# Aggregation stage: the per-edge attention weights for the Vector multiply are staged in PSUM

A Trainium2 kernel in raw Bass, reviewed for correctness before it was run.

## The reference

~~~python
import numpy as np
import jax
import jax.numpy as jnp
def _softmax(x, axis=-1):
    return jax.nn.softmax(x, axis=axis)
def _gelu(x):
    return jax.nn.gelu(x, approximate=True)
def _silu(x):
    return jax.nn.silu(x)
def _sigmoid(x):
    return jax.nn.sigmoid(x)
def _layernorm(x, axis=-1, eps=1e-05):
    m = jnp.mean(x, axis=axis, keepdims=True)
    v = jnp.var(x, axis=axis, keepdims=True)
    return (x - m) / jnp.sqrt(v + eps)
def _scatter_add(tgt, idx, src, axis=0):
    return tgt.at[idx].add(src)
def _segment_sum(src, seg, n):
    return jax.ops.segment_sum(src, seg, n)
kernel_name = 'mk_gnn_resnorm_d1_gnn_r8_62e729'
def setup_inputs(seed: int=0):
    np.random.seed(seed)
    _w = jnp.asarray
    def _rec_inputs():
        import jax
        import jax.numpy as jnp
        _gk = jax.random.key(seed)
        x = 7.22e-05 + 1 * jax.random.normal(jax.random.fold_in(_gk, 1), (6250, 256), jnp.float32)
        src = jax.random.randint(jax.random.fold_in(_gk, 2), (200000,), 0, 6250, jnp.int32)
        dst = jnp.minimum((6250 * jax.random.uniform(jax.random.fold_in(_gk, 3), (200000,)) ** 2.0).astype(jnp.int32), 49999)
        _o = jnp.argsort(dst, stable=True)
        src = src[_o]
        dst = dst[_o]
        edge_attr_5 = jax.random.uniform(jax.random.fold_in(_gk, 11), (200000, 5), jnp.float32, 0.0, 99.9996)
        node_type_19 = jax.random.randint(jax.random.fold_in(_gk, 13), (6250,), 0, 19, jnp.int32)
        return (x, src, dst, edge_attr_5, node_type_19)
    x, src, dst, edge_attr_5, node_type_19 = _rec_inputs()
    def _L0_gnn_setup():
        import jax, jax.numpy as jnp
        import numpy as np
        N = 4096
        E = 16384
        IN = 256
        OUT = 256
        TD = 32
        H = 4
        T = 19
        PROJ = OUT - 2 * TD
        DK = (OUT - TD) // H
        SQRT_DK = float(np.sqrt(DK))
        LN_EPS = 1e-05
        def time_emb(t, w, b):
            return jnp.cos(jnp.log(t + 1.0)[:, None] * w[None, :] + b[None, :])
        def typed_linear(x, W, b, node_type):
            out = jnp.zeros((x.shape[0], W.shape[2]), x.dtype)
            for t in range(W.shape[0]):
                out = jnp.where((node_type == t)[:, None], x @ W[t] + b[t], out)
            return out
        def seg_softmax(att, idx, n):
            m = jax.ops.segment_max(att, idx, num_segments=n)
            e = jnp.exp(att - m[idx])
            s = jax.ops.segment_sum(e, idx, num_segments=n)
            return e / (s[idx] + 1e-16)
        key = jax.random.key(seed)
        ks = jax.random.split(key, 8)
        x = jax.random.normal(ks[0], (N, IN), jnp.float32)
        node_type = jax.random.randint(ks[1], (N,), 0, T, jnp.int32)
        edge_index = jax.random.randint(ks[2], (2, E), 0, N, jnp.int32)
        times = jax.random.uniform(ks[3], (E, 3), jnp.float32, 0.0, 100.0)
        edge_attr = jnp.concatenate([times, node_type[edge_index[0]][:, None].astype(jnp.float32), node_type[edge_index[1]][:, None].astype(jnp.float32)], axis=1)
        s = 0.02
        Wk = jax.random.normal(ks[4], (T, IN, PROJ), jnp.float32) * s
        Wq = jax.random.normal(ks[5], (T, IN, PROJ), jnp.float32) * s
        Wv = jax.random.normal(ks[6], (T, IN, PROJ), jnp.float32) * s
        bk = jnp.zeros((T, PROJ), jnp.float32)
        bq = jnp.zeros((T, PROJ), jnp.float32)
        bv = jnp.zeros((T, PROJ), jnp.float32)
        Wa = jax.random.normal(ks[7], (T, 2 * OUT, IN), jnp.float32) * s
        ba = jnp.zeros((T, IN), jnp.float32)
        gamma = jnp.ones((T, IN), jnp.float32)
        beta = jnp.zeros((T, IN), jnp.float32)
        w_time = jnp.asarray(1.0 / 10 ** np.linspace(0, 1.5, TD), jnp.float32)
        b_time = jnp.zeros((TD,), jnp.float32)
        return dict(x=x, node_type=node_type, edge_index=edge_index, edge_attr=edge_attr, Wk=Wk, bk=bk, Wq=Wq, bq=bq, Wv=Wv, bv=bv, Wa=Wa, ba=ba, gamma=gamma, beta=beta, w_time=w_time, b_time=b_time)
    _L0_gnn_all = _L0_gnn_setup()
    _L0_gnn_in = {k: v for k, v in _L0_gnn_all.items() if k in ('Wk', 'bk', 'Wq', 'bq', 'Wv', 'bv', 'Wa', 'ba', 'gamma', 'beta', 'w_time', 'b_time')}
    del _L0_gnn_all
    return {'x': x, 'src': src, 'dst': dst, 'edge_attr_5': edge_attr_5, 'node_type_19': node_type_19, 'L0_gnn_Wk': _L0_gnn_in['Wk'], 'L0_gnn_bk': _L0_gnn_in['bk'], 'L0_gnn_Wq': _L0_gnn_in['Wq'], 'L0_gnn_bq': _L0_gnn_in['bq'], 'L0_gnn_Wv': _L0_gnn_in['Wv'], 'L0_gnn_bv': _L0_gnn_in['bv'], 'L0_gnn_Wa': _L0_gnn_in['Wa'], 'L0_gnn_ba': _L0_gnn_in['ba'], 'L0_gnn_gamma': _L0_gnn_in['gamma'], 'L0_gnn_beta': _L0_gnn_in['beta'], 'L0_gnn_w_time': _L0_gnn_in['w_time'], 'L0_gnn_b_time': _L0_gnn_in['b_time']}
def reference(x, src, dst, edge_attr_5, node_type_19, L0_gnn_Wk, L0_gnn_bk, L0_gnn_Wq, L0_gnn_bq, L0_gnn_Wv, L0_gnn_bv, L0_gnn_Wa, L0_gnn_ba, L0_gnn_gamma, L0_gnn_beta, L0_gnn_w_time, L0_gnn_b_time):
    import jax
    import jax.numpy as jnp
    def _L0_gnn_ref(x, node_type, edge_index, edge_attr, Wk, bk, Wq, bq, Wv, bv, Wa, ba, gamma, beta, w_time, b_time):
        import jax, jax.numpy as jnp
        import numpy as np
        N = 4096
        E = 16384
        IN = 256
        OUT = 256
        TD = 32
        H = 4
        T = 19
        PROJ = OUT - 2 * TD
        DK = (OUT - TD) // H
        SQRT_DK = float(np.sqrt(DK))
        LN_EPS = 1e-05
        def time_emb(t, w, b):
            return jnp.cos(jnp.log(t + 1.0)[:, None] * w[None, :] + b[None, :])
        def typed_linear(x, W, b, node_type):
            out = jnp.zeros((x.shape[0], W.shape[2]), x.dtype)
            for t in range(W.shape[0]):
                out = jnp.where((node_type == t)[:, None], x @ W[t] + b[t], out)
            return out
        def seg_softmax(att, idx, n):
            m = jax.ops.segment_max(att, idx, num_segments=n)
            e = jnp.exp(att - m[idx])
            s = jax.ops.segment_sum(e, idx, num_segments=n)
            return e / (s[idx] + 1e-16)
        row, col = (edge_index[0], edge_index[1])
        n = x.shape[0]
        K = typed_linear(x, Wk, bk, node_type)
        Q = typed_linear(x, Wq, bq, node_type)
        V = typed_linear(x, Wv, bv, node_type)
        e0 = time_emb(edge_attr[:, 0], w_time, b_time)
        e1 = time_emb(edge_attr[:, 1], w_time, b_time)
        e2 = time_emb(edge_attr[:, 2], w_time, b_time)
        def edge_msgs(Kn, Qn, Vn, ek, eq):
            k = jnp.concatenate([Kn, ek], axis=1).reshape(-1, H, DK)
            q = jnp.concatenate([Qn, eq], axis=1).reshape(-1, H, DK)
            att = jnp.einsum('ehd,ed->eh', k, q.sum(axis=1)) / SQRT_DK
            v = jnp.concatenate([Vn, ek], axis=1).reshape(-1, H, DK)
            return (att, v)
        att, v = edge_msgs(K[row], Q[col], V[row], e1, e2)
        att_i, v_i = edge_msgs(K[col], Q[row], V[col], e2, e1)
        att = seg_softmax(att, col, n)
        att_i = seg_softmax(att_i, row, n)
        res = (v * att[:, :, None]).reshape(-1, H * DK)
        res = jnp.concatenate([res, e0], axis=1)
        res_i = (v_i * att_i[:, :, None]).reshape(-1, H * DK)
        res_i = jnp.concatenate([res_i, e0], axis=1)
        agg = jax.ops.segment_sum(res, col, num_segments=n) + jax.ops.segment_sum(res_i, row, num_segments=n)
        h = jnp.concatenate([agg, agg], axis=1)
        o = typed_linear(h, Wa, ba, node_type)
        y = o + x
        mu = y.mean(axis=-1, keepdims=True)
        var = y.var(axis=-1, keepdims=True)
        yn = (y - mu) / jnp.sqrt(var + LN_EPS)
        return yn * gamma[node_type] + beta[node_type]
    edge_index = jnp.stack([src, dst])
    x = _layernorm(x + _L0_gnn_ref(x, node_type_19, edge_index, edge_attr_5, L0_gnn_Wk, L0_gnn_bk, L0_gnn_Wq, L0_gnn_bq, L0_gnn_Wv, L0_gnn_bv, L0_gnn_Wa, L0_gnn_ba, L0_gnn_gamma, L0_gnn_beta, L0_gnn_w_time, L0_gnn_b_time), axis=-1)
    return x
_drawn_inputs = setup_inputs
def setup_inputs(seed=0):
    import zlib
    import numpy as np
    out = dict(_drawn_inputs(seed))
    spreads = {'L0_gnn_bk': (0.0, 0.8),
     'L0_gnn_bq': (0.0, 0.8),
     'L0_gnn_bv': (0.0, 0.8),
     'L0_gnn_ba': (0.0, 0.8),
     'L0_gnn_gamma': (1.0, 0.2),
     'L0_gnn_beta': (0.0, 0.1),
     'L0_gnn_b_time': (0.0, 0.1)}
    factors = {'L0_gnn_Wk': 8.0, 'L0_gnn_Wq': 8.0, 'L0_gnn_Wv': 8.0}
    for name, (base, spread) in spreads.items():
        noise = np.random.default_rng([zlib.crc32(name.encode()), seed]).standard_normal(out[name].shape)
        drawn = base * np.exp(spread * noise) if base else spread * noise
        out[name] = jnp.asarray(drawn.astype(out[name].dtype))
    for name, factor in factors.items():
        out[name] = (out[name] * factor).astype(out[name].dtype)
    return out
~~~

## The kernel before

This version passed the check below.

Parts that the change does not touch are left out, as marked.

~~~python
import math
from contextlib import ExitStack
import numpy as np
import concourse.bass as bass
from concourse import mybir
F32 = mybir.dt.float32
BF16 = mybir.dt.bfloat16
F16 = mybir.dt.float16
I32 = mybir.dt.int32
ALU = mybir.AluOpType
ACT = mybir.ActivationFunctionType
AX = mybir.AxisListType.X
P = 128
MAGIC = 12582912.0
LOW = -1.0e38
PAD_LO = 128.0
LN_EPS = 1e-05
class Sizes:
    def __init__(self, x, dst, Wk, Wa, w_time):
        self.N, self.IN = x.shape
        self.E = dst.shape[0]
        self.T, _, self.PROJ = Wk.shape
# ... lines 23 to 61 left out
def chain(eng, sem, base=0):
# ... lines 63 to 67 left out
    return link, n
def bc(ap, axis, count):
    shape = list(ap.shape)
    shape.insert(axis, count)
    return ap.unsqueeze(axis).broadcast_to(shape)
class Scope:
# ... lines 74 to 76 left out
    def sb(self, name, shape, dt=F32):
        return self.ctx.enter_context(self.nc.sbuf_tensor(f"{self.tag}_{name}", shape, dt))
    def pb(self, name, shape=(P, 512), dt=F32):
        return self.ctx.enter_context(self.nc.psum_tensor(f"{self.tag}_{name}", list(shape), dt))
    def sem(self, name):
        self.held.append(self.nc.alloc_semaphore(f"{self.tag}_{name}"))
# ... lines 83 to 112 left out
def projection_weights(nc, k, S, w, Wk, bk, Wq, bq, Wv, bv):
    KO = S.KW + S.DK
    for c in range(S.KC):
        r = slice(c * P, (c + 1) * P)
        nc.scalar.dma_start(w.Wqr[:, c, :, :], Wq[:, r, :].rearrange("t p n -> p t n")).then_inc(w.s_w, 16)
        nc.scalar.dma_start(w.W[:, c, :, 0:S.PROJ], Wv[:, r, :].rearrange("t p n -> p t n")).then_inc(w.s_w, 16)
        nc.scalar.dma_start(w.W[:, c, :, KO:S.TW], Wk[:, r, :].rearrange("t p n -> p t n")).then_inc(w.s_w, 16)
    nc.scalar.dma_start(w.bias[:, :, 0:S.PROJ], bc(bv, 0, P)).then_inc(w.s_w, 16)
    nc.scalar.dma_start(w.bias[:, :, KO:S.TW], bc(bk, 0, P)).then_inc(w.s_w, 16)
    nc.scalar.dma_start(w.bqr[:], bc(bq, 0, P)).then_inc(w.s_w, 16)
def group_nodes(nc, k, S, ntype, slots, w, *params):
    T, NO, CN, NTT, N = S.T, S.NO, S.CN, S.NTT, S.N
    RN = N - CN * P
    per = 512 // NO
    parts = [(t, min(t + per, T)) for t in range(0, T, per)]
    with ExitStack() as ctx:
# ... lines 129 to 149 left out
        NIN = 16 * ((CN > 0) + (RN > 0))
# ... lines 151 to 189 left out
        def _(dve):
# ... lines 191 to 195 left out
            link(nc.vector.tensor_scalar(inval[:], ty[:], float(T), float(1 << 20), ALU.is_ge, ALU.mult))
            nc.vector.tensor_tensor(one[:], bc(ty[:], 1, T), bc(k.ramp[:, 0:T], 2, NO), ALU.is_equal).then_inc(s_one, 1)
            dve.wait_ge(s_sum, 1)
            for n, (a, b) in enumerate(parts):
# ... lines 200 to 241 left out
def project(nc, k, S, x, w, table, joint):
    H, DK, PROJ, T, KC, B, NBT, N, IN = S.H, S.DK, S.PROJ, S.T, S.KC, S.B, S.NBT, S.N, S.IN
    TAIL = PROJ - (H - 1) * DK
    WN, QO = S.TW, S.KW
    RB = 4
    RK = 3
    with ExitStack() as ctx:
# ... lines 249 to 261 left out
        def _(sp):
            sp.dma_start(joint[:, S.OUT:], x).then_inc(s_x, 16)
            for h in range(RK):
                sp.wait_ge(s_sc[h], 16 * B * ((NBT + RK - 1 - h) // RK))
            sp.wait_ge(s_x, 16)
        @block.gpsimd
        def _(pool):
# ... lines 269 to 292 left out
        def _(pe):
# ... lines 294 to 305 left out
            for n in range(NBT):
# ... lines 307 to 309 left out
                for j in range(B):
# ... lines 311 to 314 left out
                    for c in range(KC):
                        last = nc.tensor.matmul(pP[j][:, 0:WN], xT[n % 2][:, j, c * P:(c + 1) * P],
                                                W[:].rearrange("p c t n -> p c (t n)")[:, c, bass.ds(types[j] * WN, WN)],
                                                start=(c == 0), stop=(c == KC - 1))
                    last.then_inc(s_p, 1)
        @block.scalar
        def _(act):
            for n in range(NBT):
                for j in range(2):
                    act.wait_ge(s_xT, 2 * n + j + 1)
                    if n >= 2:
                        act.wait_ge(s_p, (n - 1) * B)
                    nc.scalar.activation(xT[n % 2][:, 2 * j:2 * j + 2, :], pT[n % 2][j][:], ACT.Copy).then_inc(s_xTc, 1)
        @block.vector
        def _(dve):
            link, _ = chain(dve, s_dve)
            dve.wait_ge(s_w, 16 * (3 * KC + 3))
            for to, of in ((W, Wqr), (bias, bqr)):
                lead = [slice(None)] * (len(of.shape) - 1)
# ... lines 334 to 344 left out
            for n in range(NBT):
# ... lines 346 to 348 left out
                for j in range(B):
                    dve.wait_ge(s_p, n * B + j + 1)
                    nc.vector.tensor_tensor(kv[n % RK][:, j, :], pP[j][:, 0:WN], flat[:, bass.ds(types[j] * WN, WN)], ALU.add).then_inc(s_kv, 1)
def one_hots(nc, S, k, oh_lo, oh_hi, piece, ramp_hi, par, col):
# ... lines 353 to 356 left out
def sort_edges(nc, k, S, src, dst, edge_attr, recs, otile1, bys):
    CT, SG, NO = S.CT, S.SG, S.NO
# ... lines 359 to 374 left out
def count_owners(nc, k, S, src, dst, edge_attr, recs, otile1, tails, own, piece, inval, ln, ramp_hi, oh_lo, oh_hi, tri, sel, block4, base):
    CT, CE, REST, SG, NO, NT = S.CT, S.CE, S.REST, S.SG, S.NO, S.NT
    NG = CT // SG
    LN = S.LN
    TC = -(-NT // 4)
    assert TC <= 512
    with ExitStack() as ctx:
# ... lines 382 to 440 left out
        def _(dve):
# ... lines 442 to 458 left out
            with dve.Fori(0, NG // 2) as i:
                for par in range(2):
                    dve.wait_ge(s_h, 2 * i + par)
                    one_hots(nc, S, k, oh_lo, oh_hi, piece, ramp_hi, par, (2 * i + par) * SG).then_inc(s_oh, 1)
            dve.wait_ge(s_h, NG + 1)
            for d in range(2):
# ... lines 465 to 491 left out
        def _(pe):
# ... lines 493 to 495 left out
            with pe.Fori(0, NG // 2) as i:
                for par in range(2):
                    pe.wait_ge(s_oh, 2 * i + par + 1)
                    for d in range(2):
                        for t in range(SG):
# ... lines 501 to 512 left out
def place_edges(nc, k, S, recs, bys, tails, own, piece, inval, ln, ramp_hi, oh_lo, oh_hi, tri, sel, block4, base):
    CT, SG, NO, NT, REC, LN = S.CT, S.SG, S.NO, S.NT, S.REC, S.LN
    NG = CT // SG
    U = 4
    LO = LN * NO
    with ExitStack() as ctx:
# ... lines 519 to 547 left out
        def _(sp):
            rows_of = bys.rearrange("(p c) f -> p c f", p=P)
            sp.wait_ge(s_none, 2)
            sp.dma_start(rows_of[:, NT - S.FREE:NT, :], bc(none[:], 1, S.FREE)).then_inc(s_clear, 16)
            for o in range(0, NO, 7):
                n = min(7, NO - o)
# ... lines 554 to 556 left out
                for i, c in enumerate(at):
                    sp.wait_ge(s_clear, 16 * (o + i + 1))
                    sp.dma_start(rows_of[:, bass.ds(c, 2), :], bc(none[:], 1, 2)).then_inc(s_clear, 16)
            sp.wait_ge(s_clear, 16 * (NO + 1))
        @block.scalar
        def _(act):
            def stage(g, par):
                nc.scalar.activation(own_g[:, par], own[:, :, bass.ds(g * SG, SG)], ACT.Copy)
                nc.scalar.activation(piece_g[:, par, 0:4 * SG].rearrange("p (d a t) -> p d a t", d=2, a=2), piece[:, :, :, bass.ds(g * SG, SG)], ACT.Copy).then_inc(s_stage, 1)
            def transposed(n, u):
                act.wait_ge(s_tps, n + 1)
                nc.scalar.activation(t_lo[:, u % 2], pT[:], ACT.Copy).then_inc(s_tlo, 1)
            def counters(d, n):
                act.wait_ge(s_cnt[d], n + 1)
                nc.scalar.activation(whole[:, d, :], pC[d][:, 0:LO], ACT.Copy, scale=1.0 / 512, bias=MAGIC).then_inc(s_whole, 1)
                act.wait_ge(s_whole, 2 * n + d + 1)
                nc.scalar.activation(cur[:, d, 0, :], whole[:, d, :], ACT.Copy, scale=128.0, bias=-128.0 * MAGIC).then_inc(s_cur[d], 1)
            act.wait_ge(s_addr, 1)
            stage(0, 0)
# ... lines 576 to 578 left out
            def body(g, par, i, more):
# ... lines 580 to 585 left out
                nc.scalar.activation(rec[:, par, :, S.LO], piece[:, 0, 0, bass.ds(g * SG, SG)], ACT.Copy)
                nc.scalar.activation(rec[:, par, :, S.SRC], own[:, 1, bass.ds(g * SG, SG)], ACT.Copy).then_inc(s_rec, 1)
                for u in range(U):
                    if u < U - 1:
# ... lines 590 to 595 left out
        def _(pe):
# ... lines 597 to 600 left out
            def transposes(g, par, u):
                pe.wait_ge(s_oh, g + 1)
                pe.wait_ge(s_tlo, U * g + u)
                for t in range(LN):
# ... lines 605 to 647 left out
        def _(dve):
# ... lines 649 to 654 left out
            PER = 5
            def owner_rows(g, par):
                dve.wait_ge(s_rowp, g + 1)
                nc.vector.tensor_tensor(rows[:, par], bc(pR[0:64, 0, :], 1, 4), block4[:], ALU.mult).then_inc(s_rows, 1)
            def low_parts(d, n):
                dve.wait_ge(s_cur[d], n + 1)
                nc.vector.scalar_tensor_tensor(out=cur[:, d, 1, :], in0=pC[d][:, 0:LO], scalar=0.25, in1=cur[:, d, 0, :],
                                               op0=ALU.mult, op1=ALU.subtract).then_inc(s_low[d], 1)
            one_hots(nc, S, k, oh_lo, oh_hi, piece, ramp_hi, 0, 0).then_inc(s_oh, 1)
            owner_rows(0, 0)
            for d in range(2):
                low_parts(d, 0)
            def body(g, par, i, more):
                link, n_link = chain(dve, s_link, g * PER)
                for u in range(U):
# ... lines 670 to 678 left out
                    if u == 1 and more:
                        dve.wait_ge(s_cnt[1], 2 * g + 1)
                        one_hots(nc, S, k, oh_lo, oh_hi, piece, ramp_hi, 1 - par, (g + 1) * SG).then_inc(s_oh, 1)
                    if u == 2 and more:
                        owner_rows(g + 1, 1 - par)
# ... lines 684 to 715 left out
def angle_table(nc, k, S, s, w_time, b_time, blk):
    G, TD, REC = S.G, S.TD, S.REC
# ... lines 718 to 723 left out
    def _(sp):
        sp.dma_start(wb[:, 0:TD], w_time.unsqueeze(0)).then_inc(s_w, 16)
        sp.dma_start(wb[:, TD:2 * TD], b_time.unsqueeze(0)).then_inc(s_w, 16)
        sp.wait_ge(s_blk, 1)
        for t in range(G):
            r = t * REC
            for word, col in ((0, 1), (1, 2), (2, 0)):
                sp.dma_start(blk[r + word:r + word + 1, t * F3 + col * TD:t * F3 + (col + 1) * TD], wb[:, 0:TD]).then_inc(s_w, 16)
            sp.dma_start(blk[r + S.ONE:r + S.ONE + 1, t * F3:(t + 1) * F3], bq[:]).then_inc(s_w, 16)
        sp.wait_ge(s_w, 32 + 64 * G)
    @block.vector
    def _(dve):
        link, _ = chain(dve, s_dve)
        link(nc.vector.memset(blk[:], 0.0))
        dve.wait_ge(s_w, 32)
        link(nc.vector.tensor_scalar(wb[:, 0:2 * TD], wb[:, 0:2 * TD], 1.0 / (2 * math.pi), None, ALU.mult))
        nc.vector.tensor_scalar(bq[:].rearrange("p (a b) -> p a b", a=3), bc(wb[:, TD:2 * TD], 1, 3), 0.25, None, ALU.add).then_inc(s_blk, 1)
def ring(j, size):
    return j % size
def turn_of(i, j, size, period):
    return (period // size) * i + j // size
def exchange(nc, k, S, w_time, b_time, table, recs, spill, mid, runs, bys):
    NT, G, DK, PROJ, TD, H, NO, N, RC, REC = S.NT, S.G, S.DK, S.PROJ, S.TD, S.H, S.NO, S.N, S.RC, S.REC
    NS = NT // G
    GW = 2 * PROJ + DK
    KE = PROJ + TD
    VK = 2 * PROJ
    QT = DK - TD
    F3 = 3 * TD
    HG = G // 2
    XT = HG * F3
    RW = TD + S.TW + TD
    RQ = TD + S.KW
    R = 3
    PER = 12
    TAIL = NS - NS // PER * PER
    NOW = S.NOW
    assert TAIL >= 4
    with ExitStack() as ctx:
# ... lines 763 to 792 left out
        NTAB = 16 * 3 * (1 + (NO > 1))
# ... lines 794 to 858 left out
        def _(act):
            def lows(n, i, j):
                q = ring(j, 4)
                act.wait_ge(s_rec[q], 16 * (turn_of(i, j, 4, PER) + 1))
                act.wait_ge(s_oh, n - 1 if not isinstance(n, int) else max(n - 1, 0))
                nc.scalar.activation(lob[ring(j, 2)][:], rec[q][:, :, S.LO], ACT.Copy).then_inc(s_lob, 1)
            def sources(n, i, j):
                q = ring(j, R)
                act.wait_ge(s_row[q], 16 * G * turn_of(i, j, R, PER))
                nc.scalar.activation(of[q][:], rec[ring(j, 4)][:, :, S.SRC], ACT.Copy).then_inc(s_of, 1)
            def owners(n, i, j):
                h, q, r = ring(j, 2), ring(j, 4), ring(j, R)
# ... lines 871 to 874 left out
                nc.scalar.activation(pb[r][:, :, S.SC + H:S.SC + H + 1], rec[q][:, :, S.SRC:S.SRC + 1], ACT.Copy)
                nc.scalar.activation(at[h][:, :, H:H + 1], rec[q][:, :, S.OWN:S.OWN + 1], ACT.Copy).then_inc(s_own, 1)
            def whole_turns(n):
                for u in range(2):
                    act.wait_ge(s_u[u], n + 1)
                    act.wait_ge(s_fr[u], n)
                    nc.scalar.activation(turns[:, u], pU[u], ACT.Copy, bias=MAGIC).then_inc(s_tu[u], 1)
            def gathered(n, j):
                h, q = ring(j, 2), ring(j, R)
                act.wait_ge(s_sco, n - 1 if not isinstance(n, int) else max(n - 1, 0))
                for t in range(G):
                    act.wait_ge(s_gat, n * G + t + 1)
                    nc.scalar.activation(pb[q][:, t, 0:PROJ], pG[t % 3][:, 0:PROJ], ACT.Copy)
                    nc.scalar.activation(kc[h][:, t, 0:PROJ], pG[t % 3][:, PROJ:VK], ACT.Copy).then_inc(s_ev, 1)
            def transposed(n, j):
                act.wait_ge(s_ot, n + 1)
                if not (isinstance(n, int) and n < 2):
                    act.wait_ge(s_q, n - 1)
                nc.scalar.activation(ohT[ring(j, 2)][:], pO[:], ACT.Copy).then_inc(s_otc, 1)
                act.wait_ge(s_lt, n + 1)
                nc.scalar.activation(logT[:], pX[0:G * REC, XT:XT + P], ACT.Copy).then_inc(s_ltc, 1)
            def cosines(n, i, j):
                h, q = ring(j, 2), ring(j, R)
# ... lines 898 to 930 left out
        def _(pe):
            def transposes(n, i, j):
                q = ring(j, 4)
                pe.wait_ge(s_oh, n + 1)
                pe.wait_ge(s_otc, n)
                pe.wait_ge(s_rec[q], 16 * (turn_of(i, j, 4, PER) + 1))
# ... lines 937 to 984 left out
        def _(dve):
# ... lines 986 to 988 left out
            def own_one_hots(n, j):
                h = ring(j, 2)
                dve.wait_ge(s_lob, n + 1)
                dve.wait_ge(s_ot, n)
                nc.vector.tensor_tensor(oh[:], bc(lob[h][:], 1, P), k.ramp16[:, :, 0:G], ALU.is_equal).then_inc(s_oh, 1)
            def parts_of_turns(n):
                dve.wait_ge(s_sinv, n)
# ... lines 996 to 999 left out
            def step(n, i, j, left):
# ... lines 1001 to 1006 left out
                c = kc[h]
                rq = row[q][:, :, RQ:RQ + DK]
                re = row[q][:, :, RW - TD:RW]
                rk = row[q][:, :, RQ + DK:RW].rearrange("p t (h f) -> p t h f", h=H)
                ck = c[:].rearrange("p t (h f) -> p t h f", h=H)
                dve.wait_ge(s_sin, n + 1)
                dve.wait_ge(s_own, n + 1)
                dve.wait_ge(s_ev, (n + 1) * G)
                nc.vector.tensor_copy(pQ[1][:, :, 0:QT], rq[:, :, 0:QT])
                nc.vector.tensor_tensor(pQ[1][:, :, QT:DK], rq[:, :, QT:DK], re, ALU.add)
                dve.wait_ge(s_q, n + 1)
                link(nc.vector.tensor_tensor(pQ[0][:, :, QT:DK], pQ[0][:, :, QT:DK], c[:, :, PROJ:KE], ALU.add))
                link(nc.vector.tensor_tensor(rk, rk, bc(pQ[0][:], 2, H), ALU.mult))
                nc.vector.tensor_reduce(at[h][:, :, 0:H], rk, op=ALU.add, axis=AX).then_inc(s_att, 1)
                link(nc.vector.tensor_tensor(ck, ck, bc(pQ[1][:], 2, H), ALU.mult))
                nc.vector.tensor_reduce(pb[q][:, :, S.SC:S.SC + H], ck, op=ALU.add, axis=AX).then_inc(s_sco, 1)
                assert n_link[0] == 3
# ... lines 1024 to 1030 left out
def softmax(nc, k, S, d, att_d, keys, alpha_d, mid=None, bys=None):
    TP, SPn, H, NT2 = S.TP, S.SP, S.H, S.NT2
    C = TP * P
    SCALE = 1.0 / math.sqrt(S.DK)
    with ExitStack() as ctx:
# ... lines 1036 to 1049 left out
        pF = s.pb("pF")
        s_in, s_a, s_dve, s_sub, s_exp, s_c, s_t, s_e, s_f, s_k, s_x = [
            s.sem(n) for n in ("in", "a", "dve", "sub", "exp", "c", "t", "e", "f", "k", "x")]
        if bys is not None:
# ... lines 1054 to 1058 left out
        NIN = 1 + 2 * (SPn > 1)
        @block.sync
        def _(sp):
# ... lines 1062 to 1071 left out
            for h in range(H):
                sp.wait_ge(s_exp, h + 1)
                sp.dma_start(alpha_d[0:SPn * TP, h, :].rearrange("(p t) e -> p t e", p=SPn),
                             a[:, h, :].rearrange("p (t e) -> p t e", e=P)).then_inc(s_x, 16)
            nz = 0
            while nz * P < w * H:
                rest = alpha_d[SPn * TP:NT2, :, :].rearrange("t h e -> (t h) e")
                r = min(P, w * H - nz * P)
                sp.dma_start(rest[nz * P:nz * P + r, :], zero[0:r, :]).then_inc(s_x, 16)
                nz += 1
            sp.wait_ge(s_x, 16 * (H + nz))
        @block.tensor
        def _(pe):
# ... lines 1085 to 1087 left out
            for n in range(2):
# ... lines 1089 to 1091 left out
                src = carry[:, 0:SPn] if n % 2 == 0 else carry[:, 2:SPn + 2]
                nc.tensor.transpose(pF[0:SPn, 0:H], src, k.ident[0:H, 0:H]).then_inc(s_f, 1)
        @block.gpsimd
        def _(pool):
# ... lines 1096 to 1115 left out
        def _(dve):
# ... lines 1117 to 1130 left out
            def scans(n, back, data0, src, dst, form, first, op0, op1):
# ... lines 1132 to 1140 left out
                nc.vector.tensor_tensor_scan(at(carry[:, 1:SPn + 1]), at(keep[:, form, 0:SPn]), at(pE[0:H, 0:SPn]), first, op0, op1).then_inc(s_e, 1)
                dve.wait_ge(s_f, n + 1)
                link(nc.vector.tensor_copy(cin[:], pF[0:SPn, 0:H]))
                for h in range(H):
# ... lines 1145 to 1155 left out
def to_runs(nc, k, S, s, d, crd, keys, att_d, load=None):
    NT, H, NB = S.NT, S.H, S.NB
    NK = -(-NB * 32 // P)
# ... lines 1159 to 1215 left out
    def _(act):
        for n, bs in enumerate(keyed):
            act.wait_ge(s_kt, n + 1)
            for j, b in enumerate(bs):
                last = nc.scalar.activation(keyT[0:width(b), b, :], pK[n % 2][0:width(b), j, :], ACT.Copy)
            last.then_inc(s_kc, 1)
        for n, bs in enumerate(loads):
            act.wait_ge(s_t, n + 1)
            nc.scalar.activation(attT[:, bs[0]:bs[0] + len(bs), :], pA[n % 2][:, 0:len(bs), :], ACT.Copy).then_inc(s_c, 1)
def weights(nc, k, S, d, alpha_d, al, tiles=None, of=None):
    NB, H = S.NB, S.H
    with ExitStack() as ctx2:
        s2 = Scope(nc, ctx2, f"al{d}")
        alT = s2.sb("alT", [P, NB, P])
        s_i, s_t, s_c, s_o = s2.sem("i"), s2.sem("t"), s2.sem("c"), s2.sem("o")
        pA = [s2.pb(f"pA{n}", [P, 4, P]) for n in range(2)]
        block = ctx2.enter_context(nc.Block())
        loads = [list(range(b, min(b + 4, NB))) for b in range(0, NB, 4)]
        @block.sync
        def _(sp):
            sp.dma_start(alT[:], alpha_d.rearrange("(b t) h e -> (t h) b e", t=32)).then_inc(s_i, 16)
            if tiles is not None:
                sp.dma_start(tiles[:], of).then_inc(s_o, 16)
                sp.wait_ge(s_o, 16)
        @block.tensor
        def _(pe):
            pe.wait_ge(s_i, 16)
            for n, bs in enumerate(loads):
                if n >= 2:
                    pe.wait_ge(s_c, n - 1)
                for j, b in enumerate(bs):
                    last = nc.tensor.transpose(pA[n % 2][:, j, :], alT[:, b, :], k.ident[:])
                last.then_inc(s_t, 1)
        @block.scalar
        def _(act):
            for n, bs in enumerate(loads):
                act.wait_ge(s_t, n + 1)
                nc.scalar.activation(al[:, bs[0] * 32:(bs[-1] + 1) * 32, :].rearrange("p t h -> p (t h)"),
                                     pA[n % 2][:, 0:len(bs), :].rearrange("p b e -> p (b e)"), ACT.Copy).then_inc(s_c, 1)
def aggregate(nc, k, S, s2, d, rows_v, head, al, total, crd=None, mid=None, bys=None):
    NT, G, DK, H, VW, NO = S.NT, S.G, S.DK, S.H, S.VW, S.NO
    NS = NT // G
    AW = VW + H
    HG = G // 2
    row = [s2.sb(f"row{n}", [P, G, AW]) for n in range(4)]
    oh = [s2.sb(f"oh{n}", [P, G, P]) for n in range(2)]
    off = s2.sb("off", [P, G, P])
    neg = [s2.sb(f"neg{n}", [P, G]) for n in range(2)]
    den = s2.sb("den", [P, NO, H])
    pS = [s2.pb(f"pS{n}") for n in range(8)]
    s_v = [s2.sem(f"v{n}") for n in range(4)]
    s_w, s_p, s_add, s_oh, s_neg, s_off, s_den, s_al, s_x = [s2.sem(n) for n in ("w", "p", "add", "oh", "neg", "off", "den", "al", "x")]
    block = s2.ctx.enter_context(nc.Block())
    SKIP = S.AHEAD if bys is not None else 0
    if bys is not None:
        pb = [s2.sb(f"pb{n}", [P, S.LATER, S.RC]) for n in range(4)]
        s_pb, s_sc = [[s2.sem(f"{n}{j}") for j in range(4)] for n in ("pb", "sc")]
        s_turn = s2.sem("turn")
    def rounds(eng, step):
        with eng.Fori(0, NS // 4 - 1) as i:
            for j in range(4):
                step(4 * i + j, j, i, 4)
        for j in range(4):
            step(NS - 4 + j, j, NS // 4 - 1, 3 - j)
    def load(eng, n, j):
        eng.dma_start(row[j][:, :, 0:VW], rows_v[:, bass.ds(n * G, G), 0:VW]).then_inc(s_v[j], 16)
    @block.gpsimd
    def _(pool):
        if bys is not None:
            last_slot = nc.gpsimd.to_reg(P * S.NT - 1)
            with pool.Fori(0, (NS - SKIP) // 4) as i:
                for j in range(4):
                    pool.wait_ge(s_pb[j], 16 * (i + 1))
                    pool.sem_inc(s_turn, 1)
                    for t in range(S.LATER):
                        forward(nc, S, pb[j], t, bys, last_slot).then_inc(s_sc[j], 16)
    @block.sync
    def _(sp):
        for n in range(2 if bys is not None else 4):
            load(nc.sync, n, n)
        if bys is not None:
            with sp.Fori(0, (NS - SKIP) // 4) as i:
                for j in range(4):
                    sp.wait_ge(s_sc[j], 16 * S.LATER * i)
                    sp.dma_start(pb[j][:], mid[:, bass.ds((4 * i + j + SKIP) * G + S.NOW, S.LATER), :]).then_inc(s_pb[j], 16)
            v = bys.rearrange("(p c) f -> p c f", p=P)
            for j in range(4):
                sp.wait_ge(s_sc[j], 16 * S.LATER * ((NS - SKIP) // 4))
            for a in range(0, NT, NT // 8):
                sp.dma_start(crd[:, a:a + NT // 8, :], v[:, a:a + NT // 8, S.SC:S.SC + H + 1]).then_inc(s_x, 16)
            sp.wait_ge(s_x, 16 * 8)
        else:
            def step(n, j, i, left):
                if left >= 4:
                    sp.wait_ge(s_p, (n + 2) * HG)
                    load(nc.sync, n + 4, j)
            rounds(sp, step)
    @block.tensor
    def _(pe):
        def step(n, j, i, left):
            h = j % 2
            pe.wait_ge(s_oh, n + 1)
            pe.wait_ge(s_w, n + 1)
            pe.wait_ge(s_al, n + 1)
            for t in range(G):
                if t % 2 == 0:
                    pe.wait_ge(s_add, n * HG + t // 2 + 1)
                last = nc.tensor.matmul(pS[h * HG + t // 2][:, 0:AW], oh[h][:, t, :], row[j][:, t, :],
                                        start=(t % 2 == 0), stop=(t % 2 == 1))
                if t % 2:
                    last.then_inc(s_p, 1)
        rounds(pe, step)
    @block.scalar
    def _(act):
        def step(n, j, i, left):
            h = j % 2
            nc.scalar.activation(neg[h][:], k.lo[:, bass.ds(n * G, G)], ACT.Copy, scale=-1.0).then_inc(s_neg, 1)
            nc.scalar.activation(row[j][:, :, VW:AW], al[:, bass.ds(n * G, G), :], ACT.Copy).then_inc(s_al, 1)
            act.wait_ge(s_neg, n + 1)
            for t in range(G):
                last = nc.scalar.activation(off[:, t, :], k.ramp[:], ACT.Abs, bias=neg[h][:, t:t + 1])
            last.then_inc(s_off, 1)
            act.wait_ge(s_off, n + 1)
            act.wait_ge(s_p, n * HG)
            if bys is not None and left >= 2:
                load(nc.scalar, n + 2, (j + 2) % 4)
            nc.scalar.activation(oh[h][:], off[:], ACT.Relu, bias=1.0, scale=-1.0).then_inc(s_oh, 1)
        rounds(act, step)
    @block.vector
    def _(dve):
        nc.vector.memset(den[:], 0.0).then_inc(s_p, HG)
        nc.vector.memset(total[:], 0.0).then_inc(s_add, 2 * HG)
        def weigh(n, j, i):
            dve.wait_ge(s_v[j], 16 * (i + 1))
            r = row[j][:, :, head:head + H * DK].rearrange("p t (h f) -> p t h f", h=H)
            nc.vector.tensor_tensor(r, r, bc(al[:, bass.ds(n * G, G), :], 3, DK), ALU.mult).then_inc(s_w, 1)
        def add(n, j):
            _, tiles = nc.values_load_multi_w_load_instructions(
                k.otile[d][0:1, bass.ds(n * G, G)], engines=[nc.vector.engine], min_val=0, max_val=NO - 1,
                skip_runtime_bounds_check_because="an owner's tile")
            for q in range(HG):
                dve.wait_ge(s_p, (n + 1) * HG + q + 1)
                dve.wait_ge(s_add, n * HG + 2 * HG + q)
                o = total[:, bass.ds(tiles[2 * q] * AW, AW)]
                nc.vector.tensor_tensor(o, o, pS[(j % 2) * HG + q][:, 0:AW], ALU.add).then_inc(s_add, 1)
        def step(n, j, i, left):
            if left >= 1:
                weigh(n + 1, (j + 1) % 4, i + (j == 3))
            add(n, j)
        weigh(0, 0, 0)
        rounds(dve, step)
        dve.wait_ge(s_add, NS * HG + 2 * HG)
        link, _ = chain(dve, s_den)
        sums = total[:].rearrange("p (o f) -> p o f", f=AW)
        link(nc.vector.tensor_scalar(den[:], sums[:, :, VW:AW], 1e-16, None, ALU.add))
        link(nc.vector.reciprocal(den[:], den[:]))
        for h in range(H):
            part = sums[:, :, head + h * DK:head + (h + 1) * DK]
            last = nc.vector.tensor_tensor(part, part, bc(den[:, :, h], 2, DK), ALU.mult)
        if d:
            link(last)
            e0 = 0 if head else H * DK
            old = k.acc0[:].rearrange("p (o f) -> p o f", f=AW)
            for a, b, w in ((head, k.head0, H * DK), (e0, 0 if k.head0 else H * DK, VW - H * DK)):
                nc.vector.tensor_tensor(sums[:, :, a:a + w], sums[:, :, a:a + w], old[:, :, b:b + w], ALU.add)
def store_sums(nc, k, S, total, joint, W, Wa):
    OUT, NO, N, OC = S.OUT, S.NO, S.N, S.OC
    AW = S.VW + S.H
    t = total[:].rearrange("p (o f) -> p o f", f=AW)
    with ExitStack() as ctx:
        s = Scope(nc, ctx, "sums")
        W2 = s.sb("W2", [P, OC, S.T, S.IN])
        s_o, s_w, s_wr = s.sem("o"), s.sem("w"), s.sem("wr")
        block = ctx.enter_context(nc.Block())
        @block.sync
        def _(sp):
            if NO > 1:
                sp.dma_start(joint[0:(NO - 1) * P, 0:OUT].rearrange("(o p) f -> p o f", p=P),
                             t[:, 0:NO - 1, 0:OUT]).then_inc(s_o, 16)
            sp.dma_start(joint[(NO - 1) * P:N, 0:OUT], t[0:S.LAST, NO - 1, 0:OUT]).then_inc(s_o, 16)
            sp.wait_ge(s_o, 32 if NO > 1 else 16)
        @block.scalar
        def _(act):
            for c in range(OC):
                nc.scalar.dma_start(W[:, c], Wa[:, c * P:(c + 1) * P, :].rearrange("t p n -> p t n")).then_inc(s_w, 16)
                nc.scalar.dma_start(W2[:, c], Wa[:, OUT + c * P:OUT + (c + 1) * P, :].rearrange("t p n -> p t n")).then_inc(s_w, 16)
        @block.vector
        def _(dve):
            dve.wait_ge(s_w, 32 * OC)
            nc.vector.tensor_tensor(W, W, W2[:], ALU.add).then_inc(s_wr, 1)
            dve.wait_ge(s_wr, 1)
def output(nc, k, S, W, joint, ba, gamma, beta, out):
    T, OUT, IN, B, NBT, N, OC = S.T, S.OUT, S.IN, S.B, S.NBT, S.N, S.OC
    RB = 4
    with ExitStack() as ctx:
# ... lines 1411 to 1427 left out
        pP = [[s.pb(f"pP{h}{n}", [P, 2, IN]) for n in range(2)] for h in range(2)]
        s_par, s_b, s_clr, s_aT, s_aTc, s_p, s_y, s_z, s_link, s_m1, s_m2, s_q1, s_q2, s_var, s_root, s_turn = [
            s.sem(n) for n in ("par", "b", "clr", "aT", "aTc", "p", "y", "z", "link", "m1", "m2", "q1", "q2", "var", "root", "turn")]
        s_g = [s.sem(f"g{n}") for n in range(RB)]
# ... lines 1432 to 1434 left out
        def _(sp):
            sp.dma_start(bias[:], ba.unsqueeze(0)).then_inc(s_b, 16)
            for j, of in enumerate((gamma, beta)):
                sp.dma_start(par[:, :, j * IN:(j + 1) * IN], bc(of, 0, P)).then_inc(s_par, 16)
            for h in range(2):
                sp.wait_ge(s_sc[h], 16 * B * ((NBT + 1 - h) // 2))
# ... lines 1441 to 1466 left out
        def _(pe):
# ... lines 1468 to 1480 left out
            for n in range(NBT):
# ... lines 1482 to 1487 left out
                for j in range(B):
# ... lines 1489 to 1494 left out
                    nc.tensor.matmul(pP[h][j // 2][:, j % 2, :], k.ones[0:1, :], flat[:, bass.ds(types[j] * IN, IN)],
                                     start=False, stop=True).then_inc(s_p, 1)
        @block.scalar
        def _(act):
            def turned(n):
                for j in range(2):
                    act.wait_ge(s_aT, 2 * n + j + 1)
                    if n >= 2:
                        act.wait_ge(s_p, (n - 1) * B)
                    nc.scalar.activation(aT[n % 2][:, 2 * j:2 * j + 2, :], pT[n % 2][j][:], ACT.Copy).then_inc(s_aTc, 1)
            turned(0)
            for m in range(NBT + 1):
# ... lines 1507 to 1523 left out
        def _(dve):
# ... lines 1525 to 1528 left out
            for m in range(NBT + 1):
# ... lines 1530 to 1532 left out
                if m < NBT:
                    types = tile_types(nc, k, S, nc.vector, m)
                    x = row[m % RB][:, :, OUT:OUT + IN]
                    for j in range(B):
                        dve.wait_ge(s_p, m * B + j // 2 * 2 + 2)
                        last = nc.vector.scalar_tensor_tensor(out=y[:, j, :], in0=x[:, j, :], scalar=1.0, in1=pP[m % 2][j // 2][:, j % 2, :],
                                                              op0=ALU.mult, op1=ALU.add, accum_out=total[:, 0, j:j + 1])
# ... lines 1540 to 1571 left out
def gnn_resnorm(nc, x, src, dst, edge_attr_5, node_type_19, Wk, bk, Wq, bq, Wv, bv, Wa, ba, gamma, beta, w_time, b_time, out):
    Scope.held = []
    S = Sizes(x, dst, Wk, Wa, w_time)
    slots = nc.dram_tensor("slots", [P * S.NTT, 1], I32, kind="Internal").ap()
    joint = nc.dram_tensor("joint", [S.N, S.OUT + S.IN], F32, kind="Internal").ap()
    table = nc.dram_tensor("table", [S.N, S.TW], F32, kind="Internal").ap()
    recs = nc.dram_tensor("recs", [P * S.NT, S.REC], F32, kind="Internal").ap()
    spill = nc.dram_tensor("spill", [P, S.NT, S.VW], F32, kind="Internal").ap()
    mid = nc.dram_tensor("mid", [P, S.NT, S.RC], F32, kind="Internal").ap()
    bys = nc.dram_tensor("bys", [P * S.NT, S.RC], F32, kind="Internal").ap()
    runs = nc.dram_tensor("runs", [P, S.NT, S.H + 1], F32, kind="Internal").ap()
    otile1 = nc.dram_tensor("otile1", [1, S.NT], I32, kind="Internal").ap()
    keys = [nc.dram_tensor(f"keys{d}", [S.NT2, P], F32, kind="Internal").ap() for d in range(2)]
    att = [nc.dram_tensor(f"att{d}", [S.NT2, S.H, P], F32, kind="Internal").ap() for d in range(2)]
    alpha = [nc.dram_tensor(f"alpha{d}", [S.NT2, S.H, P], F32, kind="Internal").ap() for d in range(2)]
    with ExitStack() as ctx:
# ... lines 1588 to 1598 left out
        with ExitStack() as ctx1:
# ... lines 1600 to 1604 left out
            w.bqr = s1.sb("bqr", [P, S.T, S.PROJ])
            w.s_w = s1.sem("w")
            group_nodes(nc, k, S, node_type_19, slots, w, Wk, bk, Wq, bq, Wv, bv)
            project(nc, k, S, x, w, table, joint)
        Scope.retire(nc)
        with ExitStack() as ctx2:
            s2 = Scope(nc, ctx2, "edge")
            k.otile = [s2.sb("otile0", [1, S.NT], I32)]
            sort_edges(nc, k, S, src, dst, edge_attr_5, recs, otile1, bys)
            Scope.retire(nc)
            exchange(nc, k, S, w_time, b_time, table, recs, spill, mid, runs, bys)
            Scope.retire(nc)
            AW = S.VW + S.H
            k.lo = s2.sb("lo", [P, S.NT], BF16)
            k.head0 = S.TD
            bys_v = bys.rearrange("(p c) f -> p c f", p=P)
# ... lines 1621 to 1624 left out
            Scope.retire(nc)
            k.acc0 = s2.sb("acc0", [P, S.NO * AW])
            with ExitStack() as ctx3:
                crd = Scope(nc, ctx3, "runs1").sb("crd", [P, S.NT, S.H + 1])
                with ExitStack() as ctx4:
                    al = Scope(nc, ctx4, "agg0").sb("al", [P, S.NT2, S.H])
                    weights(nc, k, S, 0, alpha[0], al)
                    with ExitStack() as ctx5:
                        aggregate(nc, k, S, Scope(nc, ctx5, "sum0"), 0, spill, k.head0, al, k.acc0, crd, mid, bys)
                Scope.retire(nc)
                with ExitStack() as ctx4:
# ... lines 1636 to 1638 left out
            with ExitStack() as ctx3:
# ... lines 1640 to 1647 left out
                W = k.acc0[:, 0:S.OC * S.T * S.IN].rearrange("p (c t n) -> p c t n", c=S.OC, t=S.T)
# ... lines 1649 to 1652 left out
_INS = ["x", "src", "dst", "edge_attr_5", "node_type_19", "L0_gnn_Wk", "L0_gnn_bk", "L0_gnn_Wq", "L0_gnn_bq", "L0_gnn_Wv",
        "L0_gnn_bv", "L0_gnn_Wa", "L0_gnn_ba", "L0_gnn_gamma", "L0_gnn_beta", "L0_gnn_w_time", "L0_gnn_b_time"]
def kernel(**inputs):
# ... lines 1656 to 1659 left out
    for name in _INS:
        a = np.ascontiguousarray(inputs[name])
        arrays[f"in_{name}"] = a
        args.append(nc.dram_tensor(f"in_{name}", a.shape, mybir.dt.from_np(a.dtype), kind="ExternalInput").ap())
    out = nc.dram_tensor("out_x", inputs["x"].shape, F32, kind="ExternalOutput").ap()
# ... lines 1665 to 1668 left out
~~~

## The change

In `aggregate`, the Vector engine scales each group's value rows by their attention weights, and both operands used to come from SBUF. The Scalar engine now copies each group's weights into unused columns of a PSUM bank, one of four `factor` views, and signals `s_f`. `weigh` then reads the rows from SBUF and the weights from PSUM. A Vector instruction with a single SBUF input, outside the 2-port perf modes, stays off the read interface it shares with GpSimd, so the forwarding DMAs issued from GpSimd should be disturbed less.

~~~diff
--- before.py
+++ after.py
@@ -1262,10 +1262,11 @@
     off = s2.sb("off", [P, G, P])
     neg = [s2.sb(f"neg{n}", [P, G]) for n in range(2)]
     den = s2.sb("den", [P, NO, H])
     pS = [s2.pb(f"pS{n}") for n in range(8)]
+    factor = [pS[2 * j][:, AW:AW + G * H].rearrange("p (t h) -> p t h", h=H) for j in range(4)]
     s_v = [s2.sem(f"v{n}") for n in range(4)]
-    s_w, s_p, s_add, s_oh, s_neg, s_off, s_den, s_al, s_x = [s2.sem(n) for n in ("w", "p", "add", "oh", "neg", "off", "den", "al", "x")]
+    s_w, s_p, s_add, s_oh, s_neg, s_off, s_den, s_al, s_x, s_f = [s2.sem(n) for n in ("w", "p", "add", "oh", "neg", "off", "den", "al", "x", "f")]
     block = s2.ctx.enter_context(nc.Block())
     SKIP = S.AHEAD if bys is not None else 0
     if bys is not None:
         pb = [s2.sb(f"pb{n}", [P, S.LATER, S.RC]) for n in range(4)]
@@ -1329,8 +1330,9 @@
     def _(act):
         def step(n, j, i, left):
             h = j % 2
             nc.scalar.activation(neg[h][:], k.lo[:, bass.ds(n * G, G)], ACT.Copy, scale=-1.0).then_inc(s_neg, 1)
+            nc.scalar.activation(factor[j], al[:, bass.ds(n * G, G), :], ACT.Copy).then_inc(s_f, 1)
             nc.scalar.activation(row[j][:, :, VW:AW], al[:, bass.ds(n * G, G), :], ACT.Copy).then_inc(s_al, 1)
             act.wait_ge(s_neg, n + 1)
             for t in range(G):
                 last = nc.scalar.activation(off[:, t, :], k.ramp[:], ACT.Abs, bias=neg[h][:, t:t + 1])
@@ -1346,10 +1348,11 @@
         nc.vector.memset(den[:], 0.0).then_inc(s_p, HG)
         nc.vector.memset(total[:], 0.0).then_inc(s_add, 2 * HG)
         def weigh(n, j, i):
             dve.wait_ge(s_v[j], 16 * (i + 1))
+            dve.wait_ge(s_f, n + 1)
             r = row[j][:, :, head:head + H * DK].rearrange("p t (h f) -> p t h f", h=H)
-            nc.vector.tensor_tensor(r, r, bc(al[:, bass.ds(n * G, G), :], 3, DK), ALU.mult).then_inc(s_w, 1)
+            nc.vector.tensor_tensor(r, r, bc(factor[j], 3, DK), ALU.mult).then_inc(s_w, 1)
         def add(n, j):
             _, tiles = nc.values_load_multi_w_load_instructions(
                 k.otile[d][0:1, bass.ds(n * G, G)], engines=[nc.vector.engine], min_val=0, max_val=NO - 1,
                 skip_runtime_bounds_check_because="an owner's tile")
~~~

## The check

The check is the build for the chip, then a run in the instruction-level simulator with its race detector on. The run must end, and the outputs must be finite and agree with the reference within bounds. The ways it can end:

A. it passes
B. a data race: two accesses to the same memory (SBUF, PSUM or DRAM) that nothing orders, a PSUM bank conflict among them
C. a semaphore race: a wait that different increments can meet, or an increment or clear that is not ordered with a wait and can change what the wait sees
D. deadlock or hang: instructions wait on each other for ever, whether the build finds the cycle, the simulator stops, or the run times out
E. NaN or inf turns up in an output or on the way
F. wrong values: finite, but they differ from the reference by more than the check allows
G. a read of memory that was never written or still holds another tile's data, or an access out of bounds
H. the build refuses the kernel: no space, an operand or instruction that the hardware rules do not allow, or a check of the builder such as low-precision accumulation
I. the chip stops the program with an error

## The review, before the run

Sizes first. `Sizes` is partly hidden. Eight banks indexed by `pS[h * HG + t // 2]` point to G = 8 and HG = 4. With H = 4 and VW = 256, AW = 260. Each `factor[j]` then takes columns 260 to 291 of a 512-column bank, so it fits. Matmul outputs and the reads in `add` stop at column 260, so no bytes overlap.

**Sharing a bank.** All eight banks are already matmul accumulators. Even trips use banks 0–3 and odd trips use banks 4–7. `factor[0..3]` lie in banks 0, 2, 4 and 6. The Trainium skill's page "PSUM — Partial Sum Buffer" says two engines in one bank and quadrant at once collide even at disjoint columns, so ordering is needed per bank.

The old code kept that order. PE waits `s_add` for the bank's add from two trips earlier, and `add` waits `s_p` for the finished pair.

**Scalar write against PE write.** `s_p` starts at HG because of the `den` memset. The last wait before the factor write of trip n is the previous step's `act.wait_ge(s_p, n * HG)`, with value (n-1)*HG. It proves only that trips up to n-3 are done.
- n = 1: `factor[1]` goes to bank 2. PE trip 0 writes bank 2 at t = 4 and 5, and needs only `s_oh`, `s_w` and `s_al` at 1 and `s_add` at 3, which the memset's 8 already meets. Nothing orders the two.
- n = 2: `factor[2]` goes to bank 4. Scalar has just raised `s_oh` to 2, which can release PE trip 1, whose first pair writes bank 4. The Scalar instructions that follow are the small `neg` copy and then this write.
- n = 3: `factor[3]` goes to bank 6. Only trip 0 is known complete, while trip 1 writes bank 6.

**Vector read against PE write.** `step` runs `weigh(n + 1, ...)` before `add(n, j)`. `weigh(1)` reads bank 2 for 1792 elements per partition, about 2 µs at one element per cycle. PE trip 0 needs only `weigh(0)`, and it writes bank 2. In the same way `weigh(2)` reads bank 4 while trip 1, released by `weigh(1)`, may write it. The new `s_f` wait orders Scalar before Vector and by itself says nothing to PE.

**Scalar write against Vector add.** `factor[3]` in bank 6 is not ordered with `add(1)` reading bank 6 at q = 2. The Scalar engine never waits on `s_add`.

**Reuse of a factor view: safe.** The write for n+4 follows a wait that proves trip n+1 is done. Trip n+1 needed `s_w` at n+2, so `weigh(n)` has finished reading.

**s_f counts: safe.** There is one increment per Scalar step, from one engine, NS in all. `weigh(n)` waits n+1, and the last wait is NS.

**Deadlock: none found.** Scalar step n+1 needs step n, whose wait requires PE trips up to n-2. By step n, Vector has already issued `weigh` up to n and `add` up to n-1. For n = 0 the wait value is 0.

**Written bits: safe.** `start=(t % 2 == 0)` clears bits and not data, so factor bytes survive. Scalar writes leave the bits alone, and no matmul addresses columns 260 and up.

**Operand rules: safe.** The Scalar output is fp32. `weigh` has one PSUM input, because `row` is in SBUF. The broadcast shape is [128, 8, 4, 56], matching `r`.

**Uninitialised reads: safe.** Each `factor[j]` is fully written before its `s_f` value is reached.

**Numerics: unchanged.** The weights are an fp32 copy of `al`.

The place that deserves the least trust is the choice of `pS[2 * j]`. Trips 1 and 2 put the staged weights in banks of the other half, which PE is filling at that moment. A detector that orders PSUM by bank should report this in the first trips. Only one that looks at bytes alone would let it pass.

Chances: A 8%, B 84%, C 1%, D 1%, E 1%, F 1%, G 1%, H 2%, I 1%.
Forecast: B

## The result

The version failed with a data race.

~~~text
PsumBankConflict: PSUM bank conflict (core 0): PE WRITE(sum0_pS2) and the earlier DVE READ(sum0_pS2) both use PSUM bank 2, partitions 0-31, and nothing orders them: the earlier instruction is DVE instruction #8104 and engine PE is only synchronized with DVE instructions through #8103. Two engines may not access one 2048-byte PSUM bank within the same 32-partition quadrant at the same time, reads included and whether or not their bytes overlap (here partitions 0-127 on DVE and 0-127 on PE): the bank is one single-ported RAM per partition and the hardware does not arbitrate. On trn2 the NEFF runs to completion and NRT reports TRAINIUM_NC_ERROR_TYPE_PSUM_COLLISION (NRT_EXEC_COMPLETED_WITH_ERR, code 1004), a colliding read can return corrupted data and a colliding Activation or DVE write is mostly dropped; measured for every pairing of a PE write, an Activation read or write and a DVE read or write in one block, clean across quadrants and across banks. Order the two with a semaphore wait, or put them on different banks. (neuron-cc's scheduler fences such pairs, in a pass concourse does not run; Tile serializes the accesses to each PSUM bank.)
Prior Instruction I-12100 : DVE TensorTensor wait:S[sum0_f]>=R[DVE_tmp_12097] out=[dt.float32@sum0_row1_set+32:[[2080, 128], [260, 8], [1, 224]]] in=[dt.float32@sum0_row1_set+32:[[2080, 128], [260, 8], [1, 224]], dt.float32@sum0_pS2_set+260:[[512, 128], [1, 32], [0, 56]]] op=AluOpType.mult  update:S[sum0_w]++1
Current Instruction I-11705 :  PE Matmult wait:S[sum0_add]>=R[PE_tmp_11702] out=[dt.float32@sum0_pS2_set:[[512, 128], [1, 260]]] in=[dt.float32@sum0_row0_set+1040:[[2080, 128], [1, 260]], dt.float32@sum0_oh0_set+512:[[1024, 128], [1, 128]]] start_tensor_calc=True stop_tensor_calc=False tile_size=(128, 128) tile_position=(0, 0) 
~~~

## The repair

A later version passed the same check. Against the failing version:

~~~diff
--- before.py
+++ after.py
@@ -1256,28 +1256,30 @@
     NT, G, DK, H, VW, NO = S.NT, S.G, S.DK, S.H, S.VW, S.NO
     NS = NT // G
     AW = VW + H
     HG = G // 2
     row = [s2.sb(f"row{n}", [P, G, AW]) for n in range(4)]
     oh = [s2.sb(f"oh{n}", [P, G, P]) for n in range(2)]
     off = s2.sb("off", [P, G, P])
     neg = [s2.sb(f"neg{n}", [P, G]) for n in range(2)]
     den = s2.sb("den", [P, NO, H])
-    pS = [s2.pb(f"pS{n}") for n in range(8)]
-    factor = [pS[2 * j][:, AW:AW + G * H].rearrange("p (t h) -> p t h", h=H) for j in range(4)]
+    SETS = 1 if bys is not None else 2
+    pS = [s2.pb(f"pS{n}") for n in range(SETS * HG)]
     s_v = [s2.sem(f"v{n}") for n in range(4)]
-    s_w, s_p, s_add, s_oh, s_neg, s_off, s_den, s_al, s_x, s_f = [s2.sem(n) for n in ("w", "p", "add", "oh", "neg", "off", "den", "al", "x", "f")]
+    s_w, s_p, s_add, s_oh, s_neg, s_off, s_den, s_al, s_x = [s2.sem(n) for n in ("w", "p", "add", "oh", "neg", "off", "den", "al", "x")]
     block = s2.ctx.enter_context(nc.Block())
     SKIP = S.AHEAD if bys is not None else 0
     if bys is not None:
         pb = [s2.sb(f"pb{n}", [P, S.LATER, S.RC]) for n in range(4)]
         s_pb, s_sc = [[s2.sem(f"{n}{j}") for j in range(4)] for n in ("pb", "sc")]
         s_turn = s2.sem("turn")
+        s_f = s2.sem("f")
+        pF = [s2.pb(f"pF{n}", [P, G, H]) for n in range(4)]
     def rounds(eng, step):
         with eng.Fori(0, NS // 4 - 1) as i:
             for j in range(4):
                 step(4 * i + j, j, i, 4)
         for j in range(4):
             step(NS - 4 + j, j, NS // 4 - 1, 3 - j)
     def load(eng, n, j):
         eng.dma_start(row[j][:, :, 0:VW], rows_v[:, bass.ds(n * G, G), 0:VW]).then_inc(s_v[j], 16)
     @block.gpsimd
@@ -1315,65 +1317,70 @@
     def _(pe):
         def step(n, j, i, left):
             h = j % 2
             pe.wait_ge(s_oh, n + 1)
             pe.wait_ge(s_w, n + 1)
             pe.wait_ge(s_al, n + 1)
             for t in range(G):
                 if t % 2 == 0:
                     pe.wait_ge(s_add, n * HG + t // 2 + 1)
-                last = nc.tensor.matmul(pS[h * HG + t // 2][:, 0:AW], oh[h][:, t, :], row[j][:, t, :],
+                last = nc.tensor.matmul(pS[j % SETS * HG + t // 2][:, 0:AW], oh[h][:, t, :], row[j][:, t, :],
                                         start=(t % 2 == 0), stop=(t % 2 == 1))
                 if t % 2:
                     last.then_inc(s_p, 1)
         rounds(pe, step)
     @block.scalar
     def _(act):
         def step(n, j, i, left):
             h = j % 2
             nc.scalar.activation(neg[h][:], k.lo[:, bass.ds(n * G, G)], ACT.Copy, scale=-1.0).then_inc(s_neg, 1)
-            nc.scalar.activation(factor[j], al[:, bass.ds(n * G, G), :], ACT.Copy).then_inc(s_f, 1)
+            if bys is not None:
+                nc.scalar.activation(pF[j][:], al[:, bass.ds(n * G, G), :], ACT.Copy).then_inc(s_f, 1)
             nc.scalar.activation(row[j][:, :, VW:AW], al[:, bass.ds(n * G, G), :], ACT.Copy).then_inc(s_al, 1)
             act.wait_ge(s_neg, n + 1)
             for t in range(G):
                 last = nc.scalar.activation(off[:, t, :], k.ramp[:], ACT.Abs, bias=neg[h][:, t:t + 1])
             last.then_inc(s_off, 1)
             act.wait_ge(s_off, n + 1)
             act.wait_ge(s_p, n * HG)
             if bys is not None and left >= 2:
                 load(nc.scalar, n + 2, (j + 2) % 4)
             nc.scalar.activation(oh[h][:], off[:], ACT.Relu, bias=1.0, scale=-1.0).then_inc(s_oh, 1)
         rounds(act, step)
     @block.vector
     def _(dve):
         nc.vector.memset(den[:], 0.0).then_inc(s_p, HG)
-        nc.vector.memset(total[:], 0.0).then_inc(s_add, 2 * HG)
+        nc.vector.memset(total[:], 0.0).then_inc(s_add, SETS * HG)
         def weigh(n, j, i):
             dve.wait_ge(s_v[j], 16 * (i + 1))
-            dve.wait_ge(s_f, n + 1)
             r = row[j][:, :, head:head + H * DK].rearrange("p t (h f) -> p t h f", h=H)
-            nc.vector.tensor_tensor(r, r, bc(factor[j], 3, DK), ALU.mult).then_inc(s_w, 1)
+            if bys is not None:
+                dve.wait_ge(s_f, n + 1)
+                factor = pF[j][:]
+            else:
+                factor = al[:, bass.ds(n * G, G), :]
+            nc.vector.tensor_tensor(r, r, bc(factor, 3, DK), ALU.mult).then_inc(s_w, 1)
         def add(n, j):
             _, tiles = nc.values_load_multi_w_load_instructions(
                 k.otile[d][0:1, bass.ds(n * G, G)], engines=[nc.vector.engine], min_val=0, max_val=NO - 1,
                 skip_runtime_bounds_check_because="an owner's tile")
             for q in range(HG):
                 dve.wait_ge(s_p, (n + 1) * HG + q + 1)
-                dve.wait_ge(s_add, n * HG + 2 * HG + q)
+                dve.wait_ge(s_add, n * HG + SETS * HG + q)
                 o = total[:, bass.ds(tiles[2 * q] * AW, AW)]
-                nc.vector.tensor_tensor(o, o, pS[(j % 2) * HG + q][:, 0:AW], ALU.add).then_inc(s_add, 1)
+                nc.vector.tensor_tensor(o, o, pS[j % SETS * HG + q][:, 0:AW], ALU.add).then_inc(s_add, 1)
         def step(n, j, i, left):
             if left >= 1:
                 weigh(n + 1, (j + 1) % 4, i + (j == 3))
             add(n, j)
         weigh(0, 0, 0)
         rounds(dve, step)
-        dve.wait_ge(s_add, NS * HG + 2 * HG)
+        dve.wait_ge(s_add, NS * HG + SETS * HG)
         link, _ = chain(dve, s_den)
         sums = total[:].rearrange("p (o f) -> p o f", f=AW)
         link(nc.vector.tensor_scalar(den[:], sums[:, :, VW:AW], 1e-16, None, ALU.add))
         link(nc.vector.reciprocal(den[:], den[:]))
         for h in range(H):
             part = sums[:, :, head + h * DK:head + (h + 1) * DK]
             last = nc.vector.tensor_tensor(part, part, bc(den[:, :, h], 2, DK), ALU.mult)
         if d:
             link(last)
~~~

## Which parts matter

Each of these was run through the same check:

- only the part of the repair at lines 1275 to 1275 (from `def rounds(eng, step):`) of the failing version: was refused by the build ("AssertionError: semaphore name "sum0_f" already allocated /   line 1670, in kernel: gnn_resnorm(nc, *args, out) /   line 1638, in gnn_resnorm: aggregate(nc, k, S, Scope(nc, ctx5, "sum0"), 0, spill, k.head0, al, k.acc0, crd, mid, bys)")
- the repair without its part at lines 1324 to 1324 (from `last = nc.tensor.matmul(pS[h * HG + t // 2][:, 0:AW], oh[h][:, t, :], `) of the failing version: was refused by the build ("IndexError: list index out of range /   line 1316, in aggregate: @block.tensor /   line 1330, in _: rounds(pe, step)")
- the repair without its part at lines 1361 to 1370 (from `dve.wait_ge(s_add, n * HG + 2 * HG + q)`) of the failing version: was refused by the build ("IndexError: list index out of range /   line 1376, in _: rounds(dve, step) /   line 1280, in rounds: step(4 * i + j, j, i, 4)")

## Why

**The lines.** The fault comes from `factor = [pS[2 * j][:, AW:AW + G * H]...]`. It puts the staged weights in spare columns of banks 0, 2, 4 and 6, which are also matmul accumulators. The bytes never overlap, but the banks do.

**What the message shows.** The DVE instruction works on `row1` and reads `pS2` from column 260. That is `weigh` with j = 1, through `factor[1]`. The PE instruction has `row0` at offset 1040 = 4 × 260 and `oh0` at 512 = 4 × 128, with start set. That is t = 4 of a step with j = 0, whose bank is h * HG + t // 2 = 2.

**Order of events, counted for n = 0.**
- Vector runs `memset(den)`, `memset(total)`, `weigh(0, 0, 0)`, then `weigh(1, ...)`, because `step` weighs before it adds.
- PE trip 0 waits for `s_oh`, `s_w` and `s_al` at 1. At t = 4 it also waits for `s_add` at 3, which the memset's 8 already meets.
- `s_w` at 1 proves only `weigh(0)`. So nothing orders the matmul into bank 2 after `weigh(1)`, which reads bank 2.

"#8104 ... only through #8103" fits this trip, where the two `weigh` calls are neighbours. The message prints no trip number, and how instructions are numbered is not shown.

**Other unordered pairs by the code, not reported.** `weigh(2)` reads bank 4 beside PE trip 1. Scalar's write of `factor[j]` in step n follows a wait that proves only trips up to n-3. So it too can meet PE in its bank: `factor[1]` meets trip 0, and `factor[0]` at n = 4 meets trip 2. Why the detector named the Vector read rather than the earlier Scalar write is not settled.

**What cures it.** `pF = [s2.pb(f"pF{n}", [P, G, H]) for n in range(4)]`, with Scalar writing and `weigh` reading `pF[j]`, takes the weights out of every bank that PE writes. Each view's reuse was already ordered through `s_p` and `s_w`. The hazard itself is gone, so this does more than quiet the checker. The pass suggests that the four small tensors do not share a bank: Scalar's write of `pF[1]` has no order with `weigh(0)` reading `pF[0]`.

**What makes room.** Eight accumulator banks leave none free, so `SETS` is 1 when `bys` is given and `pS` shrinks to four. The memset then starts `s_add` at 4, so PE on bank q of trip n waits for add q of trip n-1, which is the last reader of that bank. The price is one set of accumulators instead of two. By arithmetic, `2 * HG` left in the wait of `add` or in the final wait would never be met, and left in the memset it would free banks one trip early. None of these was seen in a run: the version without lines 1361 to 1370 kept both old waits, but it stopped in the build at the old bank index.

**Runs of parts.** Two of them show that the new bank indices in PE and in `add` are forced by the shorter `pS`, since the old ones end in `IndexError`. The third, the line-1275 part alone, only clashes with the `s_f` already allocated. None of the three isolates the race.

**The rest of the repair.** Moving the `s_f` allocation is bookkeeping. The `else` branch returns the pass without `bys` to SBUF weights, and that pass keeps its two sets. By the code it had the same shared banks and the same hazard in the failing version, and this is its cure there, but the report came from `sum0`.

## On a chip

Yes, if the two accesses overlap in time: the Trainium skill's page on PSUM says that two engines in one bank and quadrant raise a collision error, status 1004, even at disjoint columns, and that colliding reads mostly return wrong data and colliding Scalar or Vector writes are mostly dropped. The tool message agrees, though of a colliding read it says that it can return corrupted data. No run of this kernel on a chip is shown.

## The review in hindsight

The forecast was right, and so was the mechanism. The deciding step was to compare banks rather than bytes and then ask what PE trip 0 really waits for: "`weigh(1)` reads bank 2 ... PE trip 0 needs only `weigh(0)`, and it writes bank 2." That is the reported pair, down to the bank and to t = 4. The sizes inferred for the hidden `Sizes` (G = 8, AW = 260, DK = 56) agree with the printed access patterns.

There are small gaps. The Scalar write against Vector `add` is shown for `factor[3]` alone, although `factor[2]` in bank 4 at n = 6 has no order with `add(3)` at q = 0 either. The list of Scalar writes stops at n = 3, although `factor[0]` at n = 4 has the same problem in bank 0: the last wait then proves trips 0 and 1, while trip 2 writes that bank. The review also put the Scalar write first, whereas the tool reported the Vector read.

## What to carry to other kernels

Free columns in a PSUM bank are not free space: any engine that reads or writes them must be ordered with every other engine's access to that bank and quadrant. When data moves into a bank that matmuls already use, list for each trip which banks PE may be writing, and check that a wait orders each new access against it. A semaphore from the new producer to the new consumer by itself says nothing to PE. If all eight banks are accumulators, staging needs either to be ordered, by waits for example, against every other engine's access to the bank and quadrant it shares, or a bank given up; if the accumulator sets shrink, their semaphore start values, waits and indices must change together.
